# A change to a kernel

A Trainium2 kernel in raw Bass. Each change is traced through the code before it is run; then its result is given, and at the end why.

## The inputs

From the reference program:

~~~python
kernel_name = 'mk_lm_tower_d1_tok_ids1024_r4_38f841'
~~~

The reference program's inputs, by name, type and shape:

~~~text
x: int32 [16, 256]
L0_tok_w0: float32 [8000, 512]
L0_tok_w1: float32 [512, 256]
L0_attn_ln1_g: float32 [256]
L0_attn_ln1_b: float32 [256]
L0_attn_ln2_g: float32 [256]
L0_attn_ln2_b: float32 [256]
L0_attn_tm_mix_k: float32 [256]
L0_attn_tm_mix_v: float32 [256]
L0_attn_tm_mix_r: float32 [256]
L0_attn_time_decay: float32 [256]
L0_attn_time_first: float32 [256]
L0_attn_wk: float32 [256, 256]
L0_attn_wv: float32 [256, 256]
L0_attn_wr: float32 [256, 256]
L0_attn_wo: float32 [256, 256]
L0_attn_cm_mix_k: float32 [256]
L0_attn_cm_mix_r: float32 [256]
L0_attn_cwk: float32 [256, 1024]
L0_attn_cwv: float32 [1024, 256]
L0_attn_cwr: float32 [256, 256]
L0_ffn_w_gate: float32 [704, 256]
L0_ffn_w_up: float32 [704, 256]
L0_ffn_w_down: float32 [256, 704]
~~~

## The kernel

This version passes the check below. Parts that the changes do not touch are left out, as marked.

~~~python
from contextlib import ExitStack
import concourse.bass as bass
from concourse import mybir
F32 = mybir.dt.float32
F32R = mybir.dt.float32r
I32 = mybir.dt.int32
U32 = mybir.dt.uint32
ALU = mybir.AluOpType
ACT = mybir.ActivationFunctionType
AX_X = mybir.AxisListType.X
P = 128
SEQS, T = 16, 256
D = 256
H = D // P
VOCAB, E = 8000, 512
KE = E // P
FF = 1024
KF = FF // P
INTER = 704
GJ = INTER * H // P
KI = 6
TAIL = INTER - (KI - 1) * P
BLOCK = 16
TOKENS = SEQS * T
CHUNK = 512
CHUNKS = TOKENS // CHUNK
NT = TOKENS // P
TILES = CHUNK // P
CS = CHUNK // T
ROW = T + 1
EPS = 1e-5
NEVER = -1e38
BEYOND = 40.0
UNROLL = 2
AHEAD = 2
SPREAD = (2.0**22 / 6.0)**0.5
MAGIC = 5461.0 * 2.0**10
NUDGE = 1.0 - 2.0**-22
ORDER = {
# ... lines 40 to 62 left out
    def __init__(self, base):
        self.base, self.parity = base, base % UNROLL
    def times(self, n, plus=0):
        return self.base * n + plus
    def back(self, n):
        return Chunk(self.base - n)
    def exists(self):
        return 0 <= self.base < CHUNKS
class Signal:
    def __init__(self, sem, per):
        self.sem, self.per = sem, per
    def count(self, ch, n):
        return ch.times(self.per, AHEAD * self.per + n)
def walk(name, steps):
    lags = [lag for order in ORDER.values() for _, lag in order]
    for t in range(min(lags), CHUNKS + max(lags)):
        for step, lag in ORDER[name]:
            ch = Chunk(t - lag)
            if ch.exists() and not (step[0] == "w" and ch.base > 0):
                steps[step](ch)
class Jobs:
    def __init__(self, jobs, full, emptied):
        self.names, self.who = [n for n, _ in jobs], [w for _, w in jobs]
        self.full, self.emptied = full, emptied
    def slot(self, name):
        return self.names.index(name) % 2
    def emptied_by(self, k):
        return self.emptied[self.who[k]], sum(w == self.who[k] for w in self.who[:k + 1])
    def wait_free(self, pe, ch, name):
        k = self.names.index(name) - 2
        signal, n = self.emptied_by(k % len(self.names))
        pe.wait_ge(signal.sem, signal.count(ch if k >= 0 else ch.back(1), n))
    def wait_full(self, engine, ch, name):
        engine.wait_ge(self.full.sem, self.full.count(ch, self.names.index(name) + 1))
    def wait_emptied(self, engine, ch, name):
        signal, n = self.emptied_by(self.names.index(name))
        engine.wait_ge(signal.sem, signal.count(ch, n))
A_JOBS = [("xt0", "act"), ("xt1", "act"), ("e0", "act"), ("xt2", "act"), ("xt3", "act"), ("e1", "act"),
          ("n0", "act"), ("n1", "act")] + [(f"{w}{d}", "act") for w in "kvr" for d in range(H)]
B_JOBS = [("o0", "dve"), ("o1", "dve"), ("t0", "act"), ("t1", "act"), ("rr0", "act"), ("rr1", "act")] \
    + [(f"kk{m}", "act") for m in range(KF)] + [("cv0", "dve"), ("cv1", "dve")]
C_JOBS = [("q0", "dve"), ("g0", "act"), ("u0", "dve"), ("q1", "dve"), ("g1", "act"), ("u1", "dve"),
          ("hq0", "act"), ("g2", "act"), ("u2", "dve"), ("hq1", "act"), ("g3", "act"), ("u3", "dve"), ("d0", "dve"),
          ("hq2", "act"), ("hq3", "act"), ("d1", "dve")]
WKV = ["pad"] + [f"{step}{d}" for step in ("top", "gain", "now", "takev", "sumv", "sum1", "newv", "numer", "denom",
                                           "near", "fix", "avg", "att")
                 for d in range(H)]
EXPS = [f"{step}{d}" for step in ("rise", "fall", "keep", "take", "new", "log", "inv") for d in range(H)]
QUANT = 7
MIX_A, MIX_B = ("mix_k", "mix_v", "mix_r"), ("cmix_k", "cmix_r")
PARAMS = ["ln1_g", "ln1_b", "ln2_g", "ln2_b", "mix_k", "mix_v", "mix_r", "time_decay", "time_first", "cmix_k", "cmix_r"]
MIXES = PARAMS.index("mix_k")
def build(nc, x, tok_w0, tok_w1, params, wk, wv, wr, wo, cwk, cwv, cwr, w_gate, w_up, w_down, out):
    out_tiles = out.rearrange("s (u p) d -> p (s u) d", p=P)
    with ExitStack() as ctx:
        def sb(name, shape, dt=F32):
            return ctx.enter_context(nc.sbuf_tensor(name, shape, dt))
        def psum(name, shape):
            return ctx.enter_context(nc.psum_tensor(name, shape, F32))
        def sem(name):
            return ctx.enter_context(nc.semaphore(name))
        signals = []
        def signal(name, per):
            signals.append(Signal(sem(name), per))
            return signals[-1]
        ident = sb("ident", [P, P])
# ... lines 129 to 145 left out
        downT = sb("downT", [P, KI, D])
        def col(name, d):
            k = PARAMS.index(name)
            return par[:, k, d:d + 1]
        def in_rows_of(t):
            return t.rearrange("p h c t -> p (h c t)").rearrange("p (t d) -> p t d", d=D)
# ... lines 152 to 188 left out
        hqT = sb("hqT", [P, 2, KI, P])
        def flat(t):
            return t[:].rearrange("p h c r -> p (h c r)")
        def pairs(t, nb):
            return t.rearrange("p (k s b) -> p k s b", k=2, b=nb)
        NB, NBW = INTER // BLOCK, 4 * D // BLOCK
# ... lines 195 to 201 left out
        def halves(k, n):
            return kkT[:].rearrange("p k c -> p (k c)")[:, (2 * k + n) * INTER:(2 * k + n + 1) * INTER]
        def turned_part(d):
            first, last = 8 * d * P // H, min(8 * d + 8, GJ) * P // H
            return slice(first, last), psC[:, d].rearrange("p b n -> p (b n)")[:, 0:(last - first) * H].rearrange("p (n h) -> p h n", h=H)
# ... lines 207 to 209 left out
        psC = psum("psC", [P, 2, 2, 512])
# ... lines 211 to 214 left out
        s_pad, s_turned, s_cols, s_decay = sem("s_pad"), sem("s_turned"), sem("s_cols"), sem("s_decay")
        s_wq, s_wt, s_wc, s_ws, s_wd = sem("s_wq"), sem("s_wt"), sem("s_wc"), sem("s_ws"), sem("s_wd")
# ... lines 217 to 220 left out
        A = Jobs(A_JOBS, a_full, {"act": a_act})
        b_full, b_act, b_dve = signal("b_full", 16), signal("b_act", 12), signal("b_dve", 4)
        B = Jobs(B_JOBS, b_full, {"act": b_act, "dve": b_dve})
        c_full, c_act, c_dve = signal("c_full", 16), signal("c_act", 8), signal("c_dve", 8)
        C = Jobs(C_JOBS, c_full, {"act": c_act, "dve": c_dve})
# ... lines 226 to 238 left out
        def at(engine, sig, ch, n):
            engine.wait_ge(sig.sem, sig.count(ch, n))
        def hold(engine, sig, ch, n):
            at(engine, sig, ch, n)
            engine.sem_inc(s_passed, 1)
        def quantise(dve, parts, sem, count, squared):
            n = len(parts)
            def blocks(t, nb):
                return t.rearrange("p (b k) -> p b k", b=nb)
            def wide(t, p, nb):
                return t.unsqueeze(2).to_broadcast([p, nb, BLOCK])
            for stage in range(QUANT):
                for k, (data, w, big, scale, p, nb) in enumerate(parts):
# ... lines 252 to 266 left out
                    elif stage == 5:
                        op = nc.vector.scalar_tensor_tensor(out=data, in0=w.bitcast(F32), scalar=MAGIC, in1=data,
                                                            op0=ALU.add, op1=ALU.subtract)
                    else:
                        op = nc.vector.scalar_tensor_tensor(out=blocks(data, nb), in0=blocks(data, nb), scalar=-1.0,
                                                            in1=wide(scale, p, nb), op0=ALU.mult, op1=ALU.mult)
                    op.then_inc(sem, 1)
        block = ctx.enter_context(nc.Block())
        @block.sync
        def _(sp):
# ... lines 277 to 292 left out
            def store(j):
                def step(ch):
                    C.wait_emptied(sp, ch, f"d{j}")
                    sp.dma_start(out_tiles[:, bass.ds(ch.times(TILES, 2 * j), 2), :],
                                 h1[:, ch.parity, 2 * j:2 * j + 2, :]).then_inc(stored[j].sem, 16)
                return step
            walk("sp", {"c_down0": store(0), "c_down1": store(1)})
            for j in range(2):
                sp.wait_ge(stored[j].sem, 16 * (AHEAD + CHUNKS))
        @block.gpsimd
        def _(pool):
            nc.gpsimd.memset(power[:], -0.5).then_inc(s_ident, 1)
            nc.gpsimd.memset(ident[:], 0.0).then_inc(s_ident, 1)
            pool.wait_ge(s_ident, 2)
            nc.gpsimd.affine_select(out=ident[:], in_=ident[:], compare_op=ALU.not_equal, fill=1.0, base=0,
                                    pattern=[[-1, P]], channel_multiplier=1).then_inc(s_ident, 1)
            for t in (hT, hT2, keep, take, takev):
                nc.gpsimd.memset(t[:, :, :, 0:1], 0.0).then_inc(s_pad, 1)
            pool.wait_ge(s_idc, 1)
            def gather(j):
                def step(ch):
                    s = ch.parity
                    if j == 0:
                        A.wait_full(pool, ch.back(1), "xt3")
                        A.wait_emptied(pool, ch.back(2), "e1")
                        here = bass.ds(ch.times(TILES), TILES)
                        nc.gpsimd.tensor_copy(ids_now[:, s, :], ids_col[:, 0, here]).then_inc(ids_cut.sem, 1)
                        nc.gpsimd.tensor_copy(mask_now[:, s, :], ids_col[:, 1, here]).then_inc(ids_cut.sem, 1)
                        hold(pool, ids_cut, ch, 2)
                    else:
                        hold(pool, a_full, ch, A.names.index("xt1") + 1)
                    for q in range(2):
                        t = 2 * j + q
                        pool.indirect_dma_start(rows[:, q, :], None, tok_w0,
                                                bass.IndirectOffsetOnAxis(ap=ids_now[:, s, t:t + 1], axis=0)
                                                ).then_inc(rows_in[q], 16)
                return step
            def coefficients(ch, sc, mv, coef, done=0):
                n = mv.shape[1]
                nc.gpsimd.tensor_scalar(sc[:, 0], mv[:, :, 1], EPS, None, ALU.add).then_inc(coef.sem, 1)
                nc.gpsimd.tensor_scalar(sc[:, 2], mv[:, :, 0], -1.0, None, ALU.mult).then_inc(coef.sem, 1)
                at(pool, coef, ch, done + 1)
                nc.gpsimd.tensor_tensor(sc[:, 1], sc[:, 0], power[:].to_broadcast([P, n]), ALU.pow).then_inc(coef.sem, 1)
                at(pool, coef, ch, done + 3)
                nc.gpsimd.tensor_tensor(sc[:, 3], sc[:, 2], sc[:, 1], ALU.mult).then_inc(coef.sem, 1)
            def coef_a(ch):
                at(pool, a_stat, ch, 2 * TILES)
                hold(pool, a_norm, ch.back(1), 2 * TILES)
                nc.gpsimd.tensor_scalar(sc_a[:, 0], mv_a[:, :, 1], 1.0 + EPS, EPS * EPS, ALU.mult, ALU.add).then_inc(a_coef.sem, 1)
                nc.gpsimd.tensor_scalar(sc_a[:, 2], mv_a[:, :, 0], -1.0, None, ALU.mult).then_inc(a_coef.sem, 1)
                at(pool, a_coef, ch, 1)
                nc.gpsimd.tensor_tensor(sc_a[:, 8], sc_a[:, 0], power[:].to_broadcast([P, TILES]), ALU.pow).then_inc(a_coef.sem, 1)
                at(pool, a_coef, ch, 3)
                nc.gpsimd.tensor_tensor(sc_a[:, 9], sc_a[:, 2], sc_a[:, 8], ALU.mult).then_inc(a_coef.sem, 1)
                nc.gpsimd.tensor_scalar(sc_a[:, 4], mv_a[:, :, 1], EPS, None, ALU.add).then_inc(a_coef.sem, 1)
                at(pool, a_coef, ch, 5)
                nc.gpsimd.tensor_tensor(sc_a[:, 1], sc_a[:, 4], power[:].to_broadcast([P, TILES]), ALU.pow).then_inc(a_coef.sem, 1)
                at(pool, a_coef, ch, 6)
                nc.gpsimd.tensor_tensor(sc_a[:, 3], sc_a[:, 2], sc_a[:, 1], ALU.mult).then_inc(a_coef.sem, 1)
            def sum_b(ch):
                B.wait_emptied(pool, ch, "o1")
                for j in range(2):
                    at(pool, stored[j], ch.back(2), 16)
                nc.gpsimd.tensor_tensor(h1[:, ch.parity], h0[:], x1[:], ALU.add).then_inc(b_sum.sem, 1)
            def coef_b(ch):
                hold(pool, b_stat, ch, 2 * TILES)
                coefficients(ch, sc_b, mv_b, b_coef)
            def coef_c(j):
                def step(ch):
                    hold(pool, c_stat, ch, TILES * (j + 1))
                    pair = slice(2 * j, 2 * j + 2)
                    coefficients(ch, sc_c[:, :, pair], mv_c[:, pair], c_coef, 4 * j)
                return step
            walk("pool", {"gather0": gather(0), "gather1": gather(1), "a_coef": coef_a, "b_sum": sum_b, "b_coef": coef_b, "c_coef0": coef_c(0), "c_coef1": coef_c(1)})
        @block.tensor
        def _(pe):
            pe.wait_ge(s_ident, 3)
            pe.wait_ge(s_idf, 5)
            nc.tensor.transpose(psA[:, 0, 0:NT], ids_f[:, 0, :], ident[0:NT, 0:NT])
            nc.tensor.transpose(psA[:, 0, NT:2 * NT], ids_f[:, 2, :], ident[0:NT, 0:NT]).then_inc(s_idt, 1)
            def parameters(_):
                pe.wait_ge(s_par, 16 * len(PARAMS))
                nc.tensor.transpose(psB[:, 0, 0:len(PARAMS) * H], par_rows[:], ident[0:len(PARAMS) * H, 0:len(PARAMS) * H]
                                    ).then_inc(s_turned, 1)
            def turn_a(j):
                def step(ch):
                    for t in (2 * j, 2 * j + 1):
                        pe.wait_ge(rows_in[t % 2], ch.times(32, 16 * (j + 1)))
                        A.wait_free(pe, ch, f"xt{t}")
                        for k in range(KE):
                            mm = nc.tensor.transpose(psA[:, A.slot(f"xt{t}"), k * P:(k + 1) * P],
                                                     rows[:, t % 2, k * P:(k + 1) * P], ident[:])
                        mm.then_inc(a_full.sem, 1)
                return step
            def emb(j):
                def step(ch):
                    A.wait_free(pe, ch, f"e{j}")
                    pe.wait_ge(s_w1, 16)
                    for q in range(2):
                        A.wait_emptied(pe, ch, f"xt{2 * j + q}")
                        for k in range(KE):
                            mm = nc.tensor.matmul(psA[:, A.slot(f"e{j}"), q * D:(q + 1) * D], rowsT[:, q, k, :],
                                                  w1_s[:, k, :], start=(k == 0), stop=(k == KE - 1))
                    mm.then_inc(a_full.sem, 1)
                return step
            def columns(ch, jobs, names, src, ps):
                for d, name in enumerate(names):
                    jobs.wait_free(pe, ch, name)
                    for t in range(TILES):
                        mm = nc.tensor.transpose(ps(jobs.slot(name))[:, t * P:(t + 1) * P],
                                                 src[:, t, d * P:(d + 1) * P], ident[:])
                    mm.then_inc(jobs.full.sem, 1)
            def cols_a(ch):
                at(pe, a_norm, ch, TILES)
                columns(ch, A, ("n0", "n1"), norm, lambda s: psA[:, s])
            def project(name):
                w = "kvr".index(name)
                def step(ch):
                    at(pe, a_mixed, ch, 2 * (w + 1))
                    if w == 0:
                        pe.wait_ge(s_kvr, 48)
                    for d in range(H):
                        A.wait_free(pe, ch, f"{name}{d}")
                        for k in range(H):
                            mm = nc.tensor.matmul(psA[:, A.slot(f"{name}{d}")], kvr_s[:, w, k, d * P:(d + 1) * P],
                                                  mix[:, w, k].rearrange("p c t -> p (c t)"), start=(k == 0), stop=(k == H - 1))
                        mm.then_inc(a_full.sem, 1)
                return step
            def in_rows(ch, name, j, lhsT, weight, nk):
                for q in range(2):
                    for k in range(nk):
                        mm = nc.tensor.matmul(psB[:, B.slot(name), q * D:(q + 1) * D],
                                              lhsT[:, k, (2 * j + q) * P:(2 * j + q + 1) * P], weight[:, k, :],
                                              start=(k == 0), stop=(k == nk - 1))
                mm.then_inc(b_full.sem, 1)
            def out_b(j):
                def step(ch):
                    pe.wait_ge(s_w, 48)
                    pe.wait_ge(s_cols, 1)
                    at(pe, wkv, ch, len(WKV))
                    B.wait_free(pe, ch, f"o{j}")
                    in_rows(ch, f"o{j}", j, attT[:].rearrange("p h c t -> p h (c t)"), wo_s, H)
                return step
            def cols_b(ch):
                at(pe, b_norm, ch, TILES)
                columns(ch, B, ("t0", "t1"), x1, lambda s: psB[:, s])
            def key(j):
                def step(ch):
                    at(pe, b_low, ch, H)
                    if j == 0:
                        pe.wait_ge(s_key, 2)
                    for m in (2 * j, 2 * j + 1):
                        B.wait_free(pe, ch, f"kk{m}")
                        for k in range(H):
                            for p, (a, b) in enumerate(((cwk_hi, key_hi), (cwk_lo, key_hi), (cwk_hi, key_lo))):
                                mm = nc.tensor.matmul(psB[:, B.slot(f"kk{m}")], a[:, k, m * P:(m + 1) * P], b[:, k],
                                                      start=(k == 0 and p == 0), stop=(k == H - 1 and p == 2))
                        mm.then_inc(b_full.sem, 1)
                return step
            def gate_b(ch):
                at(pe, b_mixed, ch, 4)
                for j in range(2):
                    B.wait_free(pe, ch, f"rr{j}")
                    in_rows(ch, f"rr{j}", j, mix2[:, 1].rearrange("p h c t -> p h (c t)"), cwr_s, H)
            def value(j):
                def step(ch):
                    at(pe, kk_done, ch, KF)
                    B.wait_free(pe, ch, f"cv{j}")
                    in_rows(ch, f"cv{j}", j, kkT, cwv_s, KF)
                return step
            def cols_c(j):
                def step(ch):
                    at(pe, quant, ch, QUANT * (j + 1))
                    C.wait_free(pe, ch, f"q{j}")
                    if j == 0:
                        pe.wait_ge(s_wc, 4)
                        pe.wait_ge(s_wd, 2)
                    for d in range(H):
                        for q in range(2):
                            mm = nc.tensor.transpose(psC[:, C.slot(f"q{j}"), 0, (2 * d + q) * P:(2 * d + q + 1) * P],
                                                     normc[:, 2 * j + q, d * P:(d + 1) * P], ident[:])
                    mm.then_inc(c_full.sem, 1)
                return step
            def up(t):
                def step(ch):
                    C.wait_emptied(pe, ch, f"q{t // 2}")
                    for w, name in enumerate((f"g{t}", f"u{t}")):
                        C.wait_free(pe, ch, name)
                        for f in range(2):
                            for k in range(H):
                                for p, (a, b) in enumerate(((xq_hi, up_hi), (xq_lo, up_hi), (xq_hi, up_lo))):
                                    mm = nc.tensor.matmul(psC[:, C.slot(name), f, 0:INTER // 2],
                                                          a[:, k, t * P:(t + 1) * P],
                                                          b[:, w, k, f * (INTER // 2):(f + 1) * (INTER // 2)],
                                                          start=(k == 0 and p == 0), stop=(k == H - 1 and p == 2))
                        mm.then_inc(c_full.sem, 1)
                return step
            def turn_c(t):
                def step(ch):
                    name = f"hq{t}"
                    at(pe, quant, ch, QUANT * (t + 3))
                    C.wait_free(pe, ch, name)
                    for k in range(KI):
                        n = P if k < KI - 1 else TAIL
                        mm = nc.tensor.transpose(psC[0:n, C.slot(name), k // 4, (k % 4) * P:(k % 4 + 1) * P],
                                                 hq[:, t, k * P:k * P + n], ident[:])
                    mm.then_inc(c_full.sem, 1)
                return step
            def down(j):
                def step(ch):
                    name = f"d{j}"
                    C.wait_free(pe, ch, name)
                    for q in range(2):
                        C.wait_emptied(pe, ch, f"hq{2 * j + q}")
                        for k in range(KI):
                            n = P if k < KI - 1 else TAIL
                            mm = nc.tensor.matmul(psC[:, C.slot(name), 0, q * D:(q + 1) * D], hqT[0:n, q, k, :],
                                                  downT[0:n, k, :], start=(k == 0), stop=(k == KI - 1))
                    mm.then_inc(c_full.sem, 1)
                return step
            def turn_w(m):
                def step(_):
                    if m < 2:
                        pe.wait_ge(s_wq, QUANT * 2 * (m + 1))
                        for d in range(H):
                            if m:
                                pe.wait_ge(s_wc, d + 1)
                            for j in range(8 * d, min(8 * d + 8, GJ)):
                                mm = nc.tensor.transpose(psC[:, d, j % 8 // 4, (j % 4) * P:(j % 4 + 1) * P],
                                                         raw_up[:, m * GJ + j, :], ident[:])
                            mm.then_inc(s_wt, 1)
                        return
                    pe.wait_ge(s_wq, QUANT * 6)
                    for d in range(H):
                        pe.wait_ge(s_wc, 3 + d)
                        for k in range(KI):
                            n = P if k < KI - 1 else TAIL
                            mm = nc.tensor.transpose(psC[0:n, d, k // 4, (k % 4) * P:(k % 4 + 1) * P],
                                                     raw_down[:, d, k * P:k * P + n], ident[:])
                        mm.then_inc(s_wt, 1)
                return step
            def each(fn, name, n):
                return {f"{name}{j}": fn(j) for j in range(n)}
            walk("pe", {**each(turn_a, "a_turn", 2), **each(emb, "a_emb", 2), "a_cols": cols_a,
                            **{f"a_{w}": project(w) for w in "kvr"}, **each(out_b, "b_out", 2), "b_cols": cols_b,
                            "b_gate": gate_b, **each(key, "b_key", 4), **each(value, "b_value", 2), **each(cols_c, "c_cols", 2),
                            **each(up, "c_up", TILES), **each(turn_c, "c_turn", TILES), **each(down, "c_down", 2),
                            **each(turn_w, "w_turn", 3), "w_par": parameters})
        @block.scalar
        def _(act):
            for k, v in enumerate(params):
                act.dma_start(par_rows[H * k:H * (k + 1), :], v.rearrange("(h p) -> h p", p=P)).then_inc(s_par, 16)
            def parameters(_):
                td = PARAMS.index("time_decay")
                act.wait_ge(s_cols, 1)
                act.wait_ge(s_pad, 5)
                nc.scalar.activation(decay[:, 0], par[:, td, :], ACT.Exp).then_inc(s_decay, 1)
                act.wait_ge(s_decay, 1)
                nc.scalar.activation(decay[:, 1], decay[:, 0], ACT.Copy, scale=-1.0).then_inc(s_decay, 1)
            def turn_a(j):
                def step(ch):
                    for q in range(2):
                        name = f"xt{2 * j + q}"
                        A.wait_full(act, ch, name)
                        A.wait_full(act, ch if j else ch.back(1), "e0" if j else "e1")
                        nc.scalar.copy(rowsT[:, q].rearrange("p k n -> p (k n)"), psA[:, A.slot(name)]).then_inc(a_act.sem, 1)
                return step
            def emb(j):
                def step(ch):
                    name = f"e{j}"
                    at(act, ids_cut, ch, 2)
                    A.wait_full(act, ch, name)
                    if j == 0:
                        at(act, b_sum, ch.back(1), 1)
                        at(act, a_norm, ch.back(1), 2 * TILES)
                    for q in range(2):
                        t = 2 * j + q
                        a = nc.scalar.activation(h0[:, t, :], psA[:, A.slot(name), q * D:(q + 1) * D], ACT.Identity,
                                                 scale=mask_now[:, ch.parity, t:t + 1])
                    a.then_inc(a_act.sem, 1)
                return step
            def norm_a(ch):
                at(act, a_coef, ch, 4)
                at(act, wkv, ch.back(1), WKV.index("gain1") + 1)
                for t in range(TILES):
                    nc.scalar.activation(norm[:, t, :], h0[:, t, :], ACT.Identity, scale=sc_a[:, 8, t:t + 1],
                                         bias=sc_a[:, 9, t:t + 1]).then_inc(a_norm.sem, 1)
            def y_a(ch):
                at(act, a_coef, ch, 7)
                B.wait_emptied(act, ch.back(1), "o1")
                for t in range(TILES):
                    nc.scalar.activation(y[:, t, :], h0[:, t, :], ACT.Identity, scale=sc_a[:, 1, t:t + 1],
                                         bias=sc_a[:, 3, t:t + 1]).then_inc(a_norm.sem, 1)
            def affine(ch, dst, jobs, names, ps, g, b):
                for d, name in enumerate(names):
                    jobs.wait_full(act, ch, name)
                    nc.scalar.activation(dst[:, d, :, 1:ROW], ps[:, jobs.slot(name)].rearrange("p (c t) -> p c t", t=T),
                                         ACT.Identity, scale=col(g, d), bias=col(b, d)
                                         ).then_inc(jobs.emptied["act"].sem, 1)
            def part(ch, src, jobs, name, dst, params, sig):
                jobs.wait_emptied(act, ch, name)
                for w, m in enumerate(params):
                    for d in range(H):
                        nc.scalar.activation(dst[:, w, d], src[:, d, :, 1:ROW], ACT.Identity, scale=col(m, d)
                                             ).then_inc(sig.sem, 1)
            def cols_a(ch):
                at(act, a_mixed, ch.back(1), 6)
                affine(ch, hT, A, ("n0", "n1"), psA, "ln1_g", "ln1_b")
            def part_a(ch):
                A.wait_full(act, ch.back(1), "r1")
                at(act, wkv, ch.back(1), len(WKV))
                part(ch, hT, A, "n1", mix, MIX_A, a_part)
            def project(name):
                dst, last = {"k": (kT, "gain"), "v": (vT, "newv"), "r": (rT, None)}[name]
                def step(ch):
                    for d in range(H):
                        A.wait_full(act, ch, f"{name}{d}")
                        if name == "r":
                            B.wait_full(act, ch.back(1), "o1")
                        else:
                            at(act, wkv, ch.back(1), WKV.index(f"{last}{d}") + 1)
                        nc.scalar.activation(dst[:, d].rearrange("p c t -> p (c t)"), psA[:, A.slot(f"{name}{d}")],
                                             ACT.Sigmoid if name == "r" else ACT.Copy).then_inc(a_act.sem, 1)
                return step
            def exponentials(ch, names):
                for name in names:
# ... lines 619 to 633 left out
                    if step in before:
                        at(act, wkv_exp, ch, EXPS.index(f"{before[step]}{d}") + 1)
                    nc.scalar.activation(dst, src, fn, scale=scale, bias=bias).then_inc(wkv_exp.sem, 1)
            def norm_b(ch):
                at(act, b_coef, ch, 4)
                at(act, b_sum, ch, 1)
                for t in range(TILES):
                    nc.scalar.activation(x1[:, t, :], x1[:, t, :], ACT.Identity, scale=sc_b[:, 1, t:t + 1],
                                         bias=sc_b[:, 3, t:t + 1]).then_inc(b_norm.sem, 1)
            def cols_b(ch):
                at(act, b_mixed, ch.back(1), 4)
                affine(ch, hT2, B, ("t0", "t1"), psB, "ln2_g", "ln2_b")
            def part_b(ch):
                B.wait_full(act, ch.back(1), "kk7")
                B.wait_full(act, ch.back(1), "rr1")
                part(ch, hT2, B, "t1", mix2, MIX_B, b_part)
            def high_b(ch):
                B.wait_full(act, ch.back(1), "kk7")
                for d in range(H):
                    at(act, b_mixed, ch, d + 1)
                    nc.scalar.copy(key_hi[:, d], mix2[:, 0, d].rearrange("p c t -> p (c t)")).then_inc(b_high.sem, 1)
            def key_w(_):
                act.wait_ge(s_raw[3], 16)
                nc.scalar.copy(cwk_hi[:], raw_key).then_inc(s_key, 1)
            def key(j):
                def step(ch):
                    B.wait_full(act, ch.back(1), "cv1")
                    for m in (2 * j, 2 * j + 1):
                        B.wait_full(act, ch, f"kk{m}")
                        nc.scalar.activation(kkT[:, m, :], psB[:, B.slot(f"kk{m}")], ACT.Relu).then_inc(b_act.sem, 1)
                    for m in (2 * j, 2 * j + 1):
                        B.wait_emptied(act, ch, f"kk{m}")
                        nc.scalar.activation(kkT[:, m, :], kkT[:, m, :], ACT.Square).then_inc(kk_done.sem, 1)
                return step
            def gate_b(ch):
                at(act, b_fin, ch.back(1), 2)
                for j in range(2):
                    B.wait_full(act, ch, f"rr{j}")
                    nc.scalar.activation(rr[:, 2 * j:2 * j + 2, :].rearrange("p t d -> p (t d)"), psB[:, B.slot(f"rr{j}")],
                                         ACT.Sigmoid).then_inc(b_act.sem, 1)
            def norm_c(j):
                def step(ch):
                    at(act, c_coef, ch, 4 * (j + 1))
                    C.wait_full(act, ch.back(1), f"q{j}")
                    for t in (2 * j, 2 * j + 1):
                        nc.scalar.activation(normc[:, t, :], h1[:, ch.parity, t, :], ACT.Identity, scale=sc_c[:, 1, t:t + 1],
                                             bias=sc_c[:, 3, t:t + 1]).then_inc(c_norm.sem, 1)
                return step
            def cols_c(j):
                def step(ch):
                    C.wait_full(act, ch.back(1), f"u{2 * j + 1}")
                    C.wait_full(act, ch, f"q{j}")
                    nc.scalar.copy(xq_hi[:, :, 2 * j * P:2 * (j + 1) * P],
                                   psC[:, C.slot(f"q{j}"), 0].rearrange("p (h n) -> p h n", h=H)).then_inc(c_high.sem, 1)
                return step
            def up(t):
                def step(ch):
                    C.wait_full(act, ch, f"g{t}")
                    C.wait_full(act, ch.back(1), f"hq{t}")
                    nc.scalar.activation(hq[:, t].rearrange("p (f n) -> p f n", f=2), psC[:, C.slot(f"g{t}"), :, 0:INTER // 2],
                                         ACT.Silu).then_inc(c_act.sem, 1)
                return step
            def square_n(j):
                def step(ch):
                    at(act, quant, ch, QUANT * j + 4)
                    nc.scalar.activation(square[:, 0:2 * D], normc[:, 2 * j:2 * j + 2].rearrange("p t d -> p (t d)"), ACT.Square,
                                         scale=SPREAD).then_inc(squared.sem, 1)
                return step
            def square_up(t):
                def step(ch):
                    at(act, quant, ch, QUANT * (t + 2) + 4)
                    nc.scalar.activation(square[:], hq[:, t], ACT.Square, scale=SPREAD).then_inc(squared.sem, 1)
                return step
            def square_of_w(k):
                def step(_):
                    for n in range(2):
                        act.wait_ge(s_wq, 2 * QUANT * k + 6 + n + 1)
                        if k < 2:
                            src, dst = halves(k, n), square_w[n][:, 0:INTER]
                        else:
                            src, dst = raw_down[:, n, :], square_w[n][:, 0:INTER]
                        nc.scalar.activation(dst, src, ACT.Square, scale=SPREAD).then_inc(s_sq, 1)
                return step
            def turned(ps, slot, dst, last):
                nc.scalar.copy(dst[:, 0:4, :], ps[:, slot, 0].rearrange("p (k n) -> p k n", k=4))
                nc.scalar.copy(dst[:, 4, :], ps[:, slot, 1, 0:P])
                nc.scalar.copy(dst[0:TAIL, 5, :], ps[0:TAIL, slot, 1, P:2 * P]).then_inc(last, 1)
            def turn_c(t):
                def step(ch):
                    name = f"hq{t}"
                    C.wait_full(act, ch if t >= 2 else ch.back(1), "d0" if t >= 2 else "d1")
                    C.wait_full(act, ch, name)
                    turned(psC, C.slot(name), hqT[:, t % 2], c_act.sem)
                return step
            def turn_w(m):
                def step(_):
                    for d in range(H):
                        act.wait_ge(s_wt, 2 * m + d + 1)
                        if m == 2:
                            turned(psC, d, downT[:, :, d * P:(d + 1) * P], s_wd)
                        else:
                            there, here = turned_part(d)
                            nc.scalar.copy(up_hi[:, m, :, there], here).then_inc(s_ws, 1)
                return step
            def each(fn, name, n):
                return {f"{name}{j}": fn(j) for j in range(n)}
            walk("act", {**each(turn_a, "a_turn", 2), **each(emb, "a_emb", 2), "a_norm": norm_a, "a_y": y_a,
                              "a_cols": cols_a, "a_part": part_a, **{f"a_{w}": project(w) for w in "kvr"},
                              "a_wkv1": lambda ch: exponentials(ch, EXPS[0:4]), "a_wkv2": lambda ch: exponentials(ch, EXPS[4:10]),
                              "a_wkv3": lambda ch: exponentials(ch, EXPS[10:14]), "b_norm": norm_b, "b_cols": cols_b,
                              "b_part": part_b, "b_high": high_b, "w_par": parameters, "w_key": key_w, "b_gate": gate_b, **each(key, "b_key", 4), **each(norm_c, "c_norm", 2), **each(cols_c, "c_cols", 2),
                              **each(up, "c_up", TILES), **each(turn_c, "c_turn", TILES), **each(turn_w, "w_turn", 3),
                              **each(square_n, "c_sqn", 2), **each(square_up, "c_sq", TILES), **each(square_of_w, "w_sq", 3)})
        @block.vector
        def _(dve):
            dve.wait_ge(s_ids, 16)
            nc.vector.tensor_copy(ids_f[:, 0], ids_i).then_inc(s_idf, 1)
            dve.wait_ge(s_idf, 1)
            nc.vector.tensor_scalar(ids_f[:, 1], ids_f[:, 0], 0.0, float(VOCAB), ALU.is_lt, ALU.mult).then_inc(s_idf, 1)
            nc.vector.tensor_scalar(ids_f[:, 2], ids_f[:, 0], 0.0, float(D) ** 0.5, ALU.not_equal, ALU.mult).then_inc(s_idf, 1)
            dve.wait_ge(s_idf, 3)
            nc.vector.tensor_tensor(ids_f[:, 0], ids_f[:, 0], ids_f[:, 1], ALU.add).then_inc(s_idf, 1)
            dve.wait_ge(s_idf, 4)
            nc.vector.tensor_scalar(ids_f[:, 0], ids_f[:, 0], 0.0, float(VOCAB - 1), ALU.max, ALU.min).then_inc(s_idf, 1)
            dve.wait_ge(s_idt, 1)
            nc.vector.tensor_copy(ids_col[:].rearrange("p a n -> p (a n)"), psA[:, 0, 0:2 * NT]).then_inc(s_idc, 1)
            dve.wait_ge(s_pad, 5)
            def parameters(_):
                dve.wait_ge(s_turned, 1)
                nc.vector.tensor_copy(par[:].rearrange("p k h -> p (k h)"), psB[:, 0, 0:len(PARAMS) * H]).then_inc(s_cols, 1)
                dve.wait_ge(s_cols, 1)
                nc.vector.tensor_scalar(rest[:], par[:, MIXES:], -1.0, 1.0, ALU.mult, ALU.add).then_inc(s_cols, 1)
                dve.wait_ge(s_cols, 2)
            def statistics(ch, src, mv, sig):
                for t in range(TILES):
                    nc.vector.bn_stats(stat[:, t, :], src[:, t, :]).then_inc(sig.sem, 1)
                for t in range(TILES):
                    hold(dve, sig, ch, t + 1)
                    nc.vector.bn_aggr(mv[:, t, :], stat[:, t, :]).then_inc(sig.sem, 1)
            def emb(ch):
                A.wait_emptied(dve, ch, "e1")
                statistics(ch, h0, mv_a, a_stat)
            def shifted_mix(ch, src, dst, params, parts, sig):
                for w, m in enumerate(params):
                    for d in range(H):
                        at(dve, parts, ch, H * w + d + 1)
                        nc.vector.scalar_tensor_tensor(out=dst[:, w, d], in0=src[:, d, :, 0:T],
                                                       scalar=rest[:, PARAMS.index(m) - MIXES, d:d + 1], in1=dst[:, w, d],
                                                       op0=ALU.mult, op1=ALU.add).then_inc(sig.sem, 1)
            def mix_a(ch):
                shifted_mix(ch, hT, mix, MIX_A, a_part, a_mixed)
            def wkv_a(ch, part):
                def after(name):
                    at(dve, wkv, ch, WKV.index(name) + 1)
                def expd(name):
                    at(dve, wkv_exp, ch, EXPS.index(name) + 1)
                def both(where, fn):
                    if part == where:
                        for d in range(H):
                            fn(d).then_inc(wkv.sem, 1)
                now, before = slice(1, ROW), slice(0, T)
                def stt(out, in0, scalar, in1, op0, op1):
                    return nc.vector.scalar_tensor_tensor(out=out, in0=in0, scalar=scalar, in1=in1, op0=op0, op1=op1)
                def tt(out, in0, in1, op):
                    return nc.vector.tensor_tensor(out, in0, in1, op)
                def long(t, d):
                    return t[:, d].rearrange("p c r -> p (c r)")
# ... lines 801 to 803 left out
                def f_top(d):
                    if ch.base == 0:
                        dve.wait_ge(s_decay, 2)
                    A.wait_emptied(dve, ch, f"k{d}")
                    for c in range(CS):
                        i = nc.vector.tensor_tensor_scan(top[:, d, c, now], decay[:, 1, d:d + 1].to_broadcast([P, T]),
                                                         kT[:, d, c, :], NEVER, ALU.add, ALU.max)
                    return i
                both(1, f_top)
                def f_gain(d):
                    after(f"top{d}")
                    return tt(take[:, d, :, now], kT[:, d], top[:, d, :, before], ALU.subtract)
                both(1, f_gain)
                def f_now(d):
                    after(f"gain{d}")
                    A.wait_full(dve, ch, "k1")
                    return nc.vector.tensor_scalar(e_new[:, d], take[:, d, :, now], col("time_first", d), BEYOND,
                                                   ALU.add, ALU.min)
                both(1, f_now)
                def f_takev(d):
                    A.wait_emptied(dve, ch, f"v{d}")
                    expd(f"take{d}")
                    return tt(takev[:, d, :, now], take[:, d, :, now], vT[:, d], ALU.mult)
                both(2, f_takev)
                def f_sumv(d):
                    after(f"takev{d}")
                    return nc.vector.tensor_tensor_scan(long(takev, d), long(keep, d), long(takev, d), 0.0, ALU.mult, ALU.add)
                both(2, f_sumv)
                both(2, lambda d: nc.vector.tensor_tensor_scan(long(take, d), long(keep, d), long(take, d), 0.0, ALU.mult, ALU.add))
                def f_newv(d):
                    expd(f"new{d}")
                    A.wait_full(dve, ch, "v1")
                    return tt(numer[:, d], e_new[:, d], vT[:, d], ALU.mult)
                both(2, f_newv)
                def f_numer(d):
                    after(f"newv{d}")
                    return tt(numer[:, d], numer[:, d], takev[:, d, :, before], ALU.add)
                both(3, f_numer)
                def f_denom(d):
                    after(f"sum1{d}")
                    return tt(keep[:, d, :, now], e_new[:, d], take[:, d, :, before], ALU.add)
                both(3, f_denom)
                def f_near(d):
                    expd(f"inv{d}")
                    return tt(e_new[:, d], keep[:, d, :, now], take[:, d, :, now], ALU.mult)
                both(4, f_near)
                def f_fix(d):
                    after(f"near{d}")
                    return stt(numer[:, d], e_new[:, d], 2.0, numer[:, d], ALU.subtract, ALU.mult)
                both(4, f_fix)
                def f_avg(d):
                    after(f"fix{d}")
                    return tt(numer[:, d], numer[:, d], take[:, d, :, now], ALU.mult)
                both(4, f_avg)
                def f_att(d):
                    after(f"avg{d}")
                    A.wait_emptied(dve, ch, f"r{d}")
                    return stt(attT[:, d], numer[:, d], -1.0, rT[:, d], ALU.mult, ALU.mult)
                both(4, f_att)
            def out_b(ch):
                at(dve, a_norm, ch, 2 * TILES)
                B.wait_full(dve, ch.back(1), "rr1")
                dve.wait_ge(s_key, 2)
                for j in range(2):
                    B.wait_full(dve, ch, f"o{j}")
                    nc.vector.tensor_tensor(x1[:, 2 * j:2 * j + 2, :].rearrange("p t d -> p (t d)"), psB[:, B.slot(f"o{j}")],
                                            y[:, 2 * j:2 * j + 2, :].rearrange("p t d -> p (t d)"), ALU.add
                                            ).then_inc(b_dve.sem, 1)
                B.wait_emptied(dve, ch, "o1")
                statistics(ch, x1, mv_b, b_stat)
            def mix_b(ch):
                shifted_mix(ch, hT2, mix2, MIX_B, b_part, b_mixed)
            def low_b(ch):
                for d in range(H):
                    at(dve, b_high, ch, d + 1)
                    if d == 0:
                        B.wait_full(dve, ch.back(1), "kk7")
                    nc.vector.tensor_tensor(key_lo[:, d], mix2[:, 0, d].rearrange("p c t -> p (c t)"), key_hi[:, d].bitcast(F32),
                                            ALU.subtract).then_inc(b_low.sem, 1)
            def key_w(_):
                dve.wait_ge(s_key, 1)
                nc.vector.tensor_tensor(cwk_lo[:], raw_key, cwk_hi[:].bitcast(F32), ALU.subtract).then_inc(s_key, 1)
            def value(j):
                def step(ch):
                    at(dve, b_sum, ch, 1)
                    pair = slice(2 * j, 2 * j + 2)
                    r2 = rr[:, pair, :].rearrange("p t d -> p (t d)")
                    B.wait_emptied(dve, ch, f"rr{j}")
                    B.wait_full(dve, ch, f"cv{j}")
                    nc.vector.tensor_tensor(r2, psB[:, B.slot(f"cv{j}")], r2, ALU.mult).then_inc(b_dve.sem, 1)
                    B.wait_emptied(dve, ch, f"cv{j}")
                    nc.vector.tensor_tensor(h1[:, ch.parity, pair, :], h1[:, ch.parity, pair, :], rr[:, pair, :], ALU.add
                                            ).then_inc(b_fin.sem, 1)
                return step
            def statistics_c(j):
                def step(ch):
                    at(dve, b_fin, ch, j + 1)
                    tiles = (2 * j, 2 * j + 1)
                    for t in tiles:
                        nc.vector.bn_stats(stat[:, t % 2, :], h1[:, ch.parity, t, :]).then_inc(c_stat.sem, 1)
                    for t in tiles:
                        hold(dve, c_stat, ch, 2 * j + t + 1)
                        nc.vector.bn_aggr(mv_c[:, t, :], stat[:, t % 2, :]).then_inc(c_stat.sem, 1)
                return step
            def part(k, data, w, p, nb, scales=scales):
                return data, w, scales[0:p, k, 0, 0:nb], scales[0:p, k, 1, 0:nb], p, nb
            def quant_c(j):
                def step(ch):
                    at(dve, c_norm, ch, 2 * (j + 1))
                    at(dve, quant, ch if j else ch.back(1), QUANT if j else QUANT * (2 + TILES))
                    quantise(dve, [part(0, normc[:, 2 * j:2 * j + 2].rearrange("p t d -> p (t d)"), square[:, 0:2 * D], P,
                                        2 * D // BLOCK)], quant.sem, lambda k: quant.count(ch, QUANT * j + k),
                             (squared.sem, lambda k: squared.count(ch, j + k)))
                return step
            def up(t):
                def step(ch):
                    C.wait_full(dve, ch, f"u{t}")
                    C.wait_emptied(dve, ch, f"g{t}")
                    h = hq[:, t].rearrange("p (f n) -> p f n", f=2)
                    nc.vector.tensor_tensor(h, psC[:, C.slot(f"u{t}"), :, 0:INTER // 2], h, ALU.mult).then_inc(c_dve.sem, 1)
                return step
            def quant_up(t):
                def step(ch):
                    C.wait_emptied(dve, ch, f"u{t}")
                    at(dve, quant, ch, QUANT * (t + 2))
                    quantise(dve, [part(0, hq[:, t], square[:], P, INTER // BLOCK)],
                             quant.sem, lambda k: quant.count(ch, QUANT * (t + 2) + k),
                             (squared.sem, lambda k: squared.count(ch, t + 2 + k)))
                return step
            def down(j):
                def step(ch):
                    C.wait_full(dve, ch, f"d{j}")
                    pair = h1[:, ch.parity, 2 * j:2 * j + 2, :]
                    nc.vector.tensor_tensor(pair, pair, psC[:, C.slot(f"d{j}"), 0].rearrange("p (t d) -> p t d", d=D),
                                            ALU.add).then_inc(c_dve.sem, 1)
                return step
            def quant_w(k):
                def step(_):
                    dve.wait_ge(s_raw[k], 16)
                    if k < 2:
                        parts = [part(n, halves(k, n), square_w[n][:, 0:INTER], P, NB, scales_w) for n in range(2)]
                    else:
                        parts = [part(n, raw_down[:, n, :], square_w[n][:, 0:INTER], P, NB, scales_w) for n in range(2)]
                    quantise(dve, parts, s_wq, lambda n: 2 * QUANT * k + n, (s_sq, lambda n: 2 * k + n))
                return step
            def split_w(m):
                def step(_):
                    for d in range(H):
                        dve.wait_ge(s_wt, 2 * m + d + 1)
                        dve.wait_ge(s_ws, 2 * m + d + 1)
                        there, here = turned_part(d)
                        nc.vector.tensor_tensor(up_lo[:, m, :, there], here, up_hi[:, m, :, there].bitcast(F32), ALU.subtract
                                                ).then_inc(s_wc, 1)
                return step
            def split_c(j):
                def step(ch):
                    C.wait_full(dve, ch, f"q{j}")
                    at(dve, c_high, ch, j + 1)
                    pair = slice(2 * j * P, 2 * (j + 1) * P)
                    nc.vector.tensor_tensor(xq_lo[:, :, pair], psC[:, C.slot(f"q{j}"), 0].rearrange("p (h n) -> p h n", h=H),
                                            xq_hi[:, :, pair].bitcast(F32), ALU.subtract).then_inc(c_dve.sem, 1)
                return step
            def each(fn, name, n):
                return {f"{name}{j}": fn(j) for j in range(n)}
# ... lines 968 to 971 left out
_ORDER = ["x", "L0_tok_w0", "L0_tok_w1"]
_PARAMS = ["L0_attn_ln1_g", "L0_attn_ln1_b", "L0_attn_ln2_g", "L0_attn_ln2_b", "L0_attn_tm_mix_k", "L0_attn_tm_mix_v",
           "L0_attn_tm_mix_r", "L0_attn_time_decay", "L0_attn_time_first", "L0_attn_cm_mix_k", "L0_attn_cm_mix_r"]
_WEIGHTS = ["L0_attn_wk", "L0_attn_wv", "L0_attn_wr", "L0_attn_wo", "L0_attn_cwk", "L0_attn_cwv", "L0_attn_cwr",
            "L0_ffn_w_gate", "L0_ffn_w_up", "L0_ffn_w_down"]
def kernel(**inputs):
# ... lines 978 to 982 left out
    for name in _ORDER + _PARAMS + _WEIGHTS:
        a = np.ascontiguousarray(inputs[name])
        arrays[name] = a
        aps[name] = nc.dram_tensor(name, a.shape, mybir.dt.from_np(a.dtype), kind="ExternalInput").ap()
    out = nc.dram_tensor("out", (SEQS, T, D), F32, kind="ExternalOutput").ap()
# ... lines 988 to 991 left out
~~~

## The check

Each version is built for the chip and then run in the instruction-level simulator with its race detector on. The run must end, and the outputs must be finite and agree with the reference within bounds. A version can fail by a data race, a semaphore race, a deadlock, NaN or inf, wrong values, a read of memory that it has not written, or a refusal by the build. The simulator fills memory that was never written with NaN and refuses most reads of bytes that still belong to an earlier tile.

## Change 1, to the kernel above

~~~diff
--- before.py
+++ after.py
@@ -466,7 +466,7 @@
                     C.wait_free(pe, ch, f"q{j}")
                     if j == 0:
                         pe.wait_ge(s_wc, 4)
-                        pe.wait_ge(s_wd, 2)
+                        pe.wait_ge(s_wd, 6)
                     for d in range(H):
                         for q in range(2):
                             mm = nc.tensor.transpose(psC[:, C.slot(f"q{j}"), 0, (2 * d + q) * P:(2 * d + q + 1) * P],
@@ -505,9 +505,8 @@
                     for q in range(2):
                         C.wait_emptied(pe, ch, f"hq{2 * j + q}")
                         for k in range(KI):
-                            n = P if k < KI - 1 else TAIL
-                            mm = nc.tensor.matmul(psC[:, C.slot(name), 0, q * D:(q + 1) * D], hqT[0:n, q, k, :],
-                                                  downT[0:n, k, :], start=(k == 0), stop=(k == KI - 1))
+                            mm = nc.tensor.matmul(psC[:, C.slot(name), 0, q * D:(q + 1) * D], hqT[:, q, k, :],
+                                                  downT[:, k, :], start=(k == 0), stop=(k == KI - 1))
                     mm.then_inc(c_full.sem, 1)
                 return step
             def turn_w(m):
@@ -731,6 +730,12 @@
                         act.wait_ge(s_wt, 2 * m + d + 1)
                         if m == 2:
                             turned(psC, d, downT[:, :, d * P:(d + 1) * P], s_wd)
+                            nc.scalar.activation(downT[TAIL:P, KI - 1, d * P:(d + 1) * P], ident[TAIL:P, :], ACT.Copy, scale=0.0
+                                                 ).then_inc(s_wd, 1)
+                            if d:
+                                for q in range(2):
+                                    nc.scalar.activation(hqT[TAIL:P, q, KI - 1, :], ident[TAIL:P, :], ACT.Copy, scale=0.0
+                                                         ).then_inc(s_wd, 1)
                         else:
                             there, here = turned_part(d)
                             nc.scalar.copy(up_hi[:, m, :, there], here).then_inc(s_ws, 1)
~~~

### Trace

1. The diff in order. (a) `cols_c`, j == 0: the wait on `s_wd` goes from 2 to 6. (b) `down`: lhsT becomes `hqT[:, q, k, :]` and rhs `downT[:, k, :]`, so all six k contract over 128 partitions; the output stays in psC slot `C.slot(name)`, plane 0, 256 columns per q. (c) ACT `turn_w`, m == 2: for each d, a Copy with scale 0.0 from `ident[TAIL:P, :]` into `downT[TAIL:P, 5, d*128:(d+1)*128]`, plus 1 on `s_wd`. (d) For d == 1 only, two such Copies into `hqT[TAIL:P, q, 5, :]`, each plus 1 on `s_wd`.

2. Shapes. INTER = 704, KI = 6, so TAIL = 704 - 640 = 64. The output `downT[64:128, 5, 0:128]` is 64 partitions by 128; `ident[64:128, :]` is 64 by 128; `hqT[64:128, q, 5, :]` is 64 by 128. Partition starts of input and output are both 64, a quadrant boundary. ACT reads and writes SBUF, and the operands are F32 by the `sb` default. `ACT.Copy` with an immediate scale already appears as `ACT.Copy, scale=-1.0` in `parameters`. Legal.

3. Do the increments of `s_wd` reach exactly 6? d = 0: `turned(..., s_wd)` puts one on its last copy (1), then the downT fill (2). d = 1: `turned` (3), downT fill (4), hqT q=0 (5), hqT q=1 (6). The step runs once, since "w" steps are kept only for `ch.base` 0. The total equals the wait, all increments come from ACT, and no printed line waits on an intermediate value. Neither a semaphore race nor a missing increment arises.

4. Does the longer wait create a cycle? PE stops in `cols_c(0)` for chunk 0 until ACT finishes its m == 2 step. That step's waits are unchanged: `act.wait_ge(s_wt, 5)` and `6`. The new instructions sit directly after `turned` and carry no waits. ACT therefore reaches 6 whenever it formerly reached 2. ORDER is left out, but the relative place of steps is not altered. For later chunks the wait is already met.

5. Who writes `ident` before ACT reads it? Pool does the memset and then `affine_select`, whose increment makes `s_ident` 3. ACT has no wait on `s_ident`. PE, however, opens with `pe.wait_ge(s_ident, 3)`, and the `s_wt` increments are attached to later PE transposes. ACT's wait on `s_wt` >= 5 therefore comes after the identity is complete. No later line printed writes ident. The read is ordered through PE.

6. What value is written? The identity holds 0.0 and 1.0 only, so scale 0.0 gives finite 0.0 with no NaN. The ScalarE table for Copy handles fma(x, 0, 0) = 0. Copy is in every table set by the Trainium skill's page "ScalarE: Activation LUTs", so no missing function arises.

7. Is each byte of the widened operands written before `down` reads it? For downT, k = 0..3 come from `dst[:, 0:4, :]`, k = 4 from `dst[:, 4, :]`, and k = 5 rows 0..63 from the last copy, for both halves d. Rows 64..127 of k = 5 come from the two fills, columns 0..127 and 128..255. For hqT with q = 0 and 1, k = 0..4 are full and k = 5 rows 0..63 come from `turned` in `turn_c`; rows 64..127 come from the fills of step 3. Nothing unwritten remains.

8. Are those writes ordered before the PE read? The fills each count in `s_wd`, and PE passes 6 in `cols_c(0)` of chunk 0. `down(0)` of chunk 0 needs `C.wait_emptied(pe, ch, "hq0")`, which depends on `turn_c`, the quantised hq, `up` and so on `q0`. `cols_c(0)` must precede `down` in PE program order, or the passing kernel would have stalled. The rows of `turned` remain covered by c_act.

9. Could zero rows be overwritten later? `turn_c(t)` calls `turned(psC, ..., hqT[:, t % 2], ...)`, whose tail copy is `dst[0:TAIL, 5, :]`. Tiles 0 and 2 go to q = 0, tiles 1 and 3 to q = 1; rows 64..127 at k = 5 are untouched in chunk 0, in chunk 4 and in chunk 7. The tail zeros persist and are only read, so they need no write-after-read wait. The rewritten rows still wait: t >= 2 on `d0` of this chunk, t < 2 on `d1` of the chunk before.

10. Could hqT storage be shared with startup data? The views such as `raw_down` and `square_w` are defined in lines left out. `raw_down` uses 2*704 = 1408 elements per partition and hqT has 2*6*128 = 1536, so sharing is conceivable. The hqT fills run only at d = 1, after `s_wt` >= 6. That count comes from the last down transpose, behind all `raw_up` and `raw_down` transposes on PE, and TensorE completes matmuls in program order by the Trainium skill's page "TensorE: Matmul & The Clock Gate". PE itself waited for `s_wq` 42, so quantiser reads of `square_w` are done as well. `raw_key` has the shape of a 2*1024 weight, 2048 elements, too long for hqT. Sharing with those quantiser views would be harmless here.

11. The downT fill at d = 0 touches only columns 0..127 of plane 5. If that storage had been scratch for live data, the unchanged `turned` at d = 0 would already have written the same planes on rows 0..63. No separate `downT` hazard follows from the printed lines.

12. Numerics and PSUM. For k = 5 the added 64 products are 0*0, so sums are unchanged. The output region, slot, start and stop flags are the same: start at k = 0, stop at k = 5, per q columns 0..255 and 256..511 of one bank, groups one after the other. Operands start at partition 0 with 128 rows, which TensorE allows. `mm.then_inc(c_full.sem, 1)` is still on the last matmul.

13. Weighing. No fault was found. The riskiest new access is the full-height read of `hqT[:, q, 5, :]`; it is closed by the two d == 1 fills together with `pe.wait_ge(s_wd, 6)`. The remaining doubt is an unseen view over hqT that is still live during setup or used later. The forecast is that the version will run to the end with the same values.

Verdict before the run: it passes the check (chance of passing: 93 in 100).

### Result

The version passed the check. It also gave the right result on a Trainium2 chip.

## Why change 1 passed

A near version failed with a data race:

~~~text
RaceCondition: Serialization hazard (Pool instruction with Q7 core 4 writing SBUF partitions 64-79 then Pool instruction with Q7 core 0 writing SBUF partitions 64-79): the earlier instruction is Pool instruction #13 and engine Pool is only synchronized with Pool instructions through #6 when the current instruction issues; two Q7 cores both reading, or both writing, the same 16 SBUF partitions at the same time can corrupt data and hang the Pool engine (seen on trn2 hardware). Make the Pool engine wait for the earlier instruction's completion before it issues the current one.
Earlier instruction:
[cut]
~~~

From that version to this one:

~~~diff
--- before.py
+++ after.py
@@ -309,5 +309,4 @@
             for t in (hT, hT2, keep, take, takev):
                 nc.gpsimd.memset(t[:, :, :, 0:1], 0.0).then_inc(s_pad, 1)
-            nc.gpsimd.memset(downT[TAIL:P, KI - 1, :], 0.0).then_inc(s_pad, 1)
             pool.wait_ge(s_idc, 1)
             def gather(j):
@@ -468,5 +467,5 @@
                     if j == 0:
                         pe.wait_ge(s_wc, 4)
-                        pe.wait_ge(s_wd, 4)
+                        pe.wait_ge(s_wd, 6)
                     for d in range(H):
                         for q in range(2):
@@ -546,5 +545,5 @@
                 td = PARAMS.index("time_decay")
                 act.wait_ge(s_cols, 1)
-                act.wait_ge(s_pad, 6)
+                act.wait_ge(s_pad, 5)
                 nc.scalar.activation(decay[:, 0], par[:, td, :], ACT.Exp).then_inc(s_decay, 1)
                 act.wait_ge(s_decay, 1)
@@ -732,5 +731,10 @@
                         if m == 2:
                             turned(psC, d, downT[:, :, d * P:(d + 1) * P], s_wd)
-                            nc.scalar.activation(hqT[TAIL:P, d, KI - 1, :], ident[TAIL:P, :], ACT.Copy, scale=0.0).then_inc(s_wd, 1)
+                            nc.scalar.activation(downT[TAIL:P, KI - 1, d * P:(d + 1) * P], ident[TAIL:P, :], ACT.Copy, scale=0.0
+                                                 ).then_inc(s_wd, 1)
+                            if d:
+                                for q in range(2):
+                                    nc.scalar.activation(hqT[TAIL:P, q, KI - 1, :], ident[TAIL:P, :], ACT.Copy, scale=0.0
+                                                         ).then_inc(s_wd, 1)
                         else:
                             there, here = turned_part(d)
@@ -759,5 +763,5 @@
             dve.wait_ge(s_idt, 1)
             nc.vector.tensor_copy(ids_col[:].rearrange("p a n -> p (a n)"), psA[:, 0, 0:2 * NT]).then_inc(s_idc, 1)
-            dve.wait_ge(s_pad, 6)
+            dve.wait_ge(s_pad, 5)
             def parameters(_):
                 dve.wait_ge(s_turned, 1)
~~~

The easiest place to break is the fill of rows 64..127 of plane 5, which `down` now reads through `downT[:, k, :]` and `hqT[:, q, k, :]`. Four ACT Copies from `ident[TAIL:P, :]` write them. With the two increments from `turned`, `s_wd` ends at 6, and `pe.wait_ge(s_wd, 6)` stands before any `down`. In plane 5, `turn_c` later rewrites only `dst[0:TAIL, 5, :]`, so the zeros last.

The near version put the downT fill on Pool: `nc.gpsimd.memset(downT[TAIL:P, KI - 1, :], 0.0)`, right after the `hT, hT2, keep, take, takev` memsets with no wait between. Cores are counted from the operand's start. A full-height memset has core 4 on partitions 64-79; the one starting at 64 has core 0 there. The message names exactly these two writers, with Pool synchronised only through #6 and the earlier instruction being #13. That #13 is one of the pad memsets is likely. The five pad memsets all start at partition 0, so each core stays on its own rows. ACT fills with `scale=0.0` put no shifted Pool operand there.

The deciding rule, that two cores may not both write the same 16 partitions at once, comes from the message. The Trainium skill's page "GPSIMD Engine Reference" adds that consecutive Pool instructions are no barrier between Q7 cores.

The trace in hindsight. The forecast was right. Steps 3, 7 and 8 decided it: `s_wd` recounts to 1+1+1+1+2 = 6, every row of plane 5 has a writer, and PE waits for all of them. Step 5 orders the `ident` read through `s_ident` 3 and the transposes behind `s_wt`. Step 10 rested on the left-out definitions of `raw_down`, `raw_key` and `square_w`; the pass and the chip result settle its open doubt about shared storage. Step 4 leaned on the left-out ORDER. The trace did not discuss the choice of ACT over Pool for the fills, which is where the near version failed.

To carry over. When a fill of a partition tail such as rows 64..127 is added, check which engine does it: a Pool operand that starts above partition 0 directly behind full-height Pool writes needs a wait, even if the buffers differ. Also recount the semaphore total that the reader waits for.
